# A change to a kernel

A Trainium2 kernel in raw Bass. Each change is traced through the code before it is run; then its result is given, and at the end why.

## The inputs

From the reference program:

~~~python
kernel_name = 'mk_conv_preact_d1_conv_nhwc256_5f45c2'
_drawn_inputs = setup_inputs
def setup_inputs(seed: int = 0):
    np.random.seed(seed)
    _w = jnp.asarray
    def _rec_inputs():
        import jax
        import jax.numpy as jnp
        _gk = jax.random.key(seed)
        x = -8.268e-05 + 0.9999 * jax.random.normal(jax.random.fold_in(_gk, 1), (16, 112, 112, 256), jnp.float32)
        return x
    x = _rec_inputs()
    def _L0_conv_setup():
        import jax, jax.numpy as jnp
        import numpy as np
        @jax.custom_vjp
        def ste_sign(x):
            return jnp.where(x >= 0, jnp.ones((), x.dtype), -jnp.ones((), x.dtype))
        def _ste_fwd(x):
            return (ste_sign(x), x)
        def _ste_bwd(x, g):
            return (g * (jnp.abs(x) <= 1).astype(g.dtype),)
        ste_sign.defvjp(_ste_fwd, _ste_bwd)
        key = jax.random.key(seed)
        k1, k2 = jax.random.split(key)
        x = jax.random.normal(k1, (16, 112, 112, 256), dtype=jnp.float32)
        kernel = jax.random.normal(k2, (3, 3, 256, 1), dtype=jnp.float32) * 0.1
        return {'x': x, 'kernel': kernel}
    _L0_conv_all = _L0_conv_setup()
    _L0_conv_in = {k: v for k, v in _L0_conv_all.items() if k in ('kernel', )}
    del _L0_conv_all
    return {
        "x": x,
        "L0_conv_kernel": _L0_conv_in["kernel"],
    }
def setup_inputs(seed=0):
    import zlib
    import numpy as np
    out = dict(_drawn_inputs(seed))
    spreads = {}
    factors = {}
    for name, (base, spread) in spreads.items():
        noise = np.random.default_rng([zlib.crc32(name.encode()), seed]).standard_normal(out[name].shape)
        drawn = base * np.exp(spread * noise) if base else spread * noise
        out[name] = jnp.asarray(drawn.astype(out[name].dtype))
    for name, factor in factors.items():
        out[name] = (out[name] * factor).astype(out[name].dtype)
    return out
~~~

## The kernel

This version passes the check below.

~~~python
from contextlib import ExitStack
import concourse.bass as bass
from concourse import mybir
F32 = mybir.dt.float32
FP8 = mybir.dt.float8e4
U8 = mybir.dt.uint8
U32 = mybir.dt.uint32
I32 = mybir.dt.int32
ALU = mybir.AluOpType
ACT = mybir.ActivationFunctionType
IMAGES, H, W, C = 16, 112, 112, 256
TAPS = 3
GC = 8
QC = 4
QUADS = GC // QC
HALVES = 2
GROUPS = C // GC
HALF_GROUPS = GROUPS // HALVES
SIDES = 2
SW = W // SIDES
SLOTS = 3
PIECES = 14
CW = SW // PIECES
STORE_LEAD = 4
PAIR = 2
PAIRS = GROUPS // PAIR
HALF_PAIRS = PAIRS // HALVES
PC = PAIR * GC
STEPS = SIDES * PAIRS
SUMS = SIDES * GROUPS
LEAD = 2
BATCHES = ((0, 1), (1, 2), (2, 3), (3, 4), (4, 5), (5, 6), (6, 8), (8, 10), (10, 13), (13, 16))
FLAG_BUFS = 3
FLAG_BYTES = PC * (SW + 1)
CONV_BUFS = 3
MATS = TAPS * GC
FULL = 128
WORD = 4
ROWS = H + TAPS * WORD
GROUP_BYTES = MATS * H + FULL - H
PERIOD = 8
QUARTER = 96
MASK_STEPS = 10
ROUND = 3
def conv_preact(nc: bass.Bass, x: bass.AP, kern: bass.AP, out: bass.AP):
    kern_rows = kern.rearrange("a b c m -> a (b c m)")
    x_rows = x.rearrange("b h w c -> (b h) w c")
    out_rows = out.rearrange("b h w c -> (b h) w c")
    TC = TAPS * C
    LOAD_ROWS = FULL
    with ExitStack() as ctx:
        def sb(name, shape, dt):
            return ctx.enter_context(nc.sbuf_tensor(name, shape, dt))
        def sem(name):
            return ctx.enter_context(nc.semaphore(name))
        slots = sb("slots", [FULL, SLOTS, SW + 1, C], F32)
        bands = sb("bands", [ROWS, HALF_GROUPS * GROUP_BYTES], FP8)
        pattern = sb("pattern", [ROWS, GROUPS, MATS, PERIOD], FP8)
        flags = sb("flags", [ROWS, FLAG_BUFS, FLAG_BYTES], FP8)
        sums = sb("sums", [H, SIDES, GROUPS], F32)
        averager = sb("averager", [H, 1], F32)
        word_mask = sb("word_mask", [ROWS, H // WORD], I32)
        conv = [ctx.enter_context(nc.psum_tensor(f"conv{i}", [FULL, GC * FULL], F32))
                for i in range(CONV_BUFS)]
        averages = [ctx.enter_context(nc.psum_tensor(f"averages{k}", [H, 512], F32))
                    for k in range(2)]
        left_loaded = [sem(f"left_loaded{j}") for j in range(ROUND)]
        edge_loaded = sem("edge_loaded")
        right_loaded = sem("right_loaded")
        stored = [[sem(f"stored{s}_{k}") for k in range(PIECES)] for s in range(SIDES)]
        taps_cleared = sem("taps_cleared")
        taps_loaded = sem("taps_loaded")
        averager_ready = sem("averager_ready")
        mask_step = sem("mask_step")
        pads_ready = sem("pads_ready")
        pattern_step = sem("pattern_step")
        bands_ready = sem("bands_ready")
        edges_saved = sem("edges_saved")
        constants_ready = sem("constants_ready")
        sums_ready = sem("sums_ready")
        averages_ready = sem("averages_ready")
        flags_ready = sem("flags_ready")
        conv_ready = sem("conv_ready")
        added = sem("added")
        TAP_BYTES = PERIOD * TC * 4
        taps = bands[:, 0:TAP_BYTES].bitcast(F32).rearrange("p (x j) -> p x j", x=PERIOD)
        spare_bytes = 4 * (H + H // WORD + PERIOD)
        spare = bands[:, TAP_BYTES:TAP_BYTES + spare_bytes].bitcast(F32)
        place_mask = bands[:, TAP_BYTES + spare_bytes:TAP_BYTES + spare_bytes + PERIOD].bitcast(U8)
        in_band, in_word, in_place = (spare[0:H, 0:H], spare[:, H:H + H // WORD],
                                      spare[:, H + H // WORD:])
        band_words = bands[:, :].bitcast(U32).rearrange("p (g n) -> p g n", g=HALF_GROUPS)
        band_ints = bands[:, :].bitcast(I32).rearrange("p (g n) -> p g n", g=HALF_GROUPS)
        pattern_words = pattern[:, :, :, :].rearrange("p g m b -> p (g m b)").bitcast(U32)
        pattern_ints = pattern[:, :, :, :].rearrange("p g m b -> p g (m b)").bitcast(I32)
        PW = PERIOD // 4
        def slot_of(image, side):
            return (SIDES * image + side) % SLOTS
        def columns(side):
            return slice(side, side + SW)
        def step_of(s):
            side, t = s // PAIRS, s % PAIRS
            return side, (t + HALF_PAIRS * side) % PAIRS
        def step_flags(s):
            return flags[:, s % FLAG_BUFS, :].rearrange("p (q w c) -> p q w c", q=PC // QC, c=QC)
        block = ctx.enter_context(nc.Block())
        @block.sync
        def _(sp):
            def piece(side, k):
                return (slice(side + k * CW, side + (k + 1) * CW),
                        slice(side * SW + k * CW, side * SW + (k + 1) * CW))
            def load(i, side, k):
                rows = LOAD_ROWS if i < IMAGES - 1 else H
                cols, at = piece(side, k)
                landed = (left_loaded[i % ROUND] if side == 0 else edge_loaded if k == 0 else right_loaded)
                sp.dma_start(slots[0:rows, slot_of(i, side), cols, :],
                             x_rows[i * H:i * H + rows, at, :]).then_inc(landed, 16)
            def store(i, side, k):
                cols, at = piece(side, k)
                sp.dma_start(out_rows[i * H:(i + 1) * H, at, :],
                             slots[0:H, slot_of(i, side), cols, :]).then_inc(stored[side][k], 16)
            def turn(i, side, ahead):
                sp.wait_ge(added, STEPS * i + PAIRS * (side + 1))
                for k in range(PIECES + STORE_LEAD):
                    if k < PIECES:
                        store(i, side, k)
                    n = k - STORE_LEAD
                    if n >= 0 and ahead < IMAGES:
                        sp.wait_ge(stored[side][n], 16 * (i + 1))
                        if side == 0 and n + 1 < PIECES:
                            sp.wait_ge(stored[side][n + 1], 16 * (i + 1))
                        load(ahead, 1 - side, n)
            load(0, 0, 0)
            sp.wait_ge(taps_cleared, 2)
            for r in range(PERIOD):
                rows = taps[r:H:PERIOD, :, :]
                for dh_hi, dh_lo in (((0, 0), (1, 2)) if r == PERIOD - 1 else
                                     ((0, 1), (2, 2)) if r == 0 else ((0, 2),)):
                    places = range((r + 1 - dh_lo) % PERIOD, (r + 1 - dh_hi) % PERIOD + 1)
                    src = kern_rows[dh_lo:(dh_hi - 1 if dh_hi else None):-1, :]
                    sp.dma_start(rows[:, places[0]:places[-1] + 1, :],
                                 src.unsqueeze(0).to_broadcast([H // PERIOD, len(places), TC])
                                 ).then_inc(taps_loaded, 16)
            for dh in range(TAPS):
                rows = taps[H + dh * WORD:H + (dh + 1) * WORD, :, :]
                src = kern_rows[dh:dh + 1, :].unsqueeze(0).to_broadcast([WORD, PERIOD, TC])
                sp.dma_start(rows, src).then_inc(taps_loaded, 16)
            for i, side in ((0, 0), (0, 1), (1, 0)):
                for k in range(1 if (i, side) == (0, 0) else 0, PIECES):
                    load(i, side, k)
            for i in range(IMAGES):
                turn(i, 0, i + 1)
                turn(i, 1, i + 2)
            for side in range(SIDES):
                for k in range(PIECES):
                    sp.wait_ge(stored[side][k], 16 * IMAGES)
        @block.gpsimd
        def _(pool):
            nc.gpsimd.memset(taps[:, 0:PERIOD // 2, :], 0.0).then_inc(taps_cleared, 1)
            nc.gpsimd.memset(averager[:, :], 1.0 / (H * W * GC)).then_inc(averager_ready, 1)
            nc.gpsimd.memset(flags[:, :, :], -0.5).then_inc(constants_ready, 1)
            nc.gpsimd.memset(in_band, 255.0)
            nc.gpsimd.memset(in_place, 0.0)
            nc.gpsimd.memset(in_word, 1.0).then_inc(mask_step, 1)
            pool.wait_ge(mask_step, 1)
            nc.gpsimd.affine_select(out=in_band, in_=in_band, compare_op=ALU.is_ge,
                                    fill=0.0, base=1, pattern=[[1, H]], channel_multiplier=-1)
            nc.gpsimd.affine_select(out=in_word[0:H, :], in_=in_word[0:H, :],
                                    compare_op=ALU.is_ge, fill=0.0, base=WORD,
                                    pattern=[[WORD, H // WORD]],
                                    channel_multiplier=-1).then_inc(mask_step, 1)
            pool.wait_ge(mask_step, 2)
            nc.gpsimd.affine_select(out=in_band, in_=in_band, compare_op=ALU.is_ge,
                                    fill=0.0, base=1, pattern=[[-1, H]], channel_multiplier=1)
            nc.gpsimd.affine_select(out=in_word[0:H, :], in_=in_word[0:H, :],
                                    compare_op=ALU.is_ge, fill=0.0, base=1,
                                    pattern=[[-WORD, H // WORD]],
                                    channel_multiplier=1).then_inc(mask_step, 1)
            pool.wait_ge(mask_step, 3)
            last = ROWS - QUARTER - 1
            nc.gpsimd.affine_select(out=in_word[QUARTER:, :], in_=in_word[QUARTER:, :],
                                    compare_op=ALU.not_equal, fill=0.0,
                                    base=-(H - QUARTER) * FULL, pattern=[[1, H // WORD]],
                                    channel_multiplier=FULL).then_inc(mask_step, 1)
            pool.wait_ge(mask_step, 4)
            nc.gpsimd.affine_select(out=in_word[QUARTER:, :], in_=in_word[QUARTER:, :],
                                    compare_op=ALU.not_equal, fill=0.0,
                                    base=-last * FULL - (H // WORD - 1), pattern=[[1, H // WORD]],
                                    channel_multiplier=FULL).then_inc(mask_step, 1)
            pool.wait_ge(mask_step, 5)
            nc.gpsimd.tensor_copy(word_mask[:, :], in_word).then_inc(mask_step, 1)
            for k in range(TAPS + 1):
                pool.wait_ge(mask_step, 6 + k)
                nc.gpsimd.affine_select(out=in_place[QUARTER:, :], in_=in_place[QUARTER:, :],
                                        compare_op=ALU.not_equal, fill=255.0,
                                        base=QUARTER - H + WORD * (1 - k), pattern=[[-1, PERIOD]],
                                        channel_multiplier=1).then_inc(mask_step, 1)
            pool.wait_ge(mask_step, MASK_STEPS)
            pool.wait_ge(pattern_step, 5 + TAPS)
            def build(g):
                dst = band_ints[:, g % HALF_GROUPS, 0:MATS * H // 4].rearrange(
                    "p (m a b) -> p m a b", m=MATS, b=PW)
                src = pattern_ints[:, g, :].rearrange("p (m b) -> p m b", b=PW)
                src = src.unsqueeze(2).to_broadcast([ROWS, MATS, H // PERIOD, PW])
                msk = word_mask[:, :].rearrange("p (a b) -> p a b", b=PW)
                msk = msk.unsqueeze(1).to_broadcast([ROWS, MATS, H // PERIOD, PW])
                nc.gpsimd.tensor_tensor(dst, src, msk, ALU.mult).then_inc(bands_ready, 1)
            def image(i):
                for side in range(SIDES):
                    for t in range(HALF_PAIRS):
                        pool.wait_ge(conv_ready, i * STEPS + side * PAIRS + t + 1)
                        for k in range(PAIR):
                            build((1 - side) * HALF_GROUPS + t * PAIR + k)
            for g in range(HALF_GROUPS):
                build(g)
            image(0)
            with pool.Fori(0, (IMAGES - 1) // ROUND) as r:
                for j in range(ROUND):
                    image(r * ROUND + j + 1)
        @block.scalar
        def _(act):
            def side_sums(i, j, side):
                if i is not None:
                    act.wait_ge(averages_ready, i * len(BATCHES))
                for g in range(GROUPS):
                    here = slots[0:H, slot_of(j, side), columns(side), g * GC:(g + 1) * GC]
                    nc.scalar.activation(here, here, ACT.Copy, accum_out=sums[:, side, g:g + 1]
                                         ).then_inc(sums_ready, 1)
            def image(i, j, round_, after_first=True):
                act.wait_ge(left_loaded[j], 16 * PIECES * (round_ + 1))
                side_sums(i if after_first else None, j, 0)
                act.wait_ge(edge_loaded, 16 * (i + 1))
                act.wait_ge(sums_ready, i * SUMS + GROUPS)
                left, right = slot_of(j, 0), slot_of(j, 1)
                nc.scalar.copy(slots[0:H, right, 0, :], slots[0:H, left, SW - 1, :])
                nc.scalar.copy(slots[0:H, left, SW, :], slots[0:H, right, 1, :]
                               ).then_inc(edges_saved, 1)
                act.wait_ge(right_loaded, 16 * (PIECES - 1) * (i + 1))
                act.wait_ge(edges_saved, i + 1)
                side_sums(None, j, 1)
            image(0, 0, 0, after_first=False)
            with act.Fori(0, (IMAGES - 1) // ROUND) as r:
                for j in range(ROUND):
                    image(r * ROUND + j + 1, (j + 1) % ROUND, r + (j + 1) // ROUND)
        @block.tensor
        def _(pe):
            pe.wait_ge(averager_ready, 1)
            pe.wait_ge(constants_ready, 1)
            pe.wait_ge(pads_ready, 1)
            def side_averages(i, b, side):
                first, end = BATCHES[b]
                these = slice(first * PAIR, end * PAIR)
                pe.wait_ge(sums_ready, i * SUMS + (GROUPS + PAIR * end if side else GROUPS))
                average = nc.tensor.matmul(averages[b % 2][:, these],
                                           averager[:, :].to_broadcast([H, H]),
                                           sums[:, side, these],
                                           start=side == 0, stop=side == SIDES - 1)
                if side == SIDES - 1:
                    average.then_inc(averages_ready, 1)
            def batch_averages(i, b):
                pe.wait_ge(flags_ready, i * STEPS + BATCHES[b - 2][1])
                for side in range(SIDES):
                    side_averages(i, b, side)
            def first_averages(i, after_first):
                if after_first:
                    pe.wait_ge(flags_ready, i * STEPS)
                for side in range(SIDES):
                    for b in range(LEAD):
                        side_averages(i, b, side)
            def channel(sums_to, moving, g, c, side):
                for dw in (1, 0, 2):
                    at = g * GROUP_BYTES + (dw * GC + c) * H
                    lo = max(0, 1 - dw - side)
                    hi = min(SW, SW + 2 - dw - side)
                    off = dw - 1 + side
                    product = nc.tensor.matmul(sums_to[:, lo:hi], bands[:, at:at + FULL],
                                               moving[:, lo + off:hi + off],
                                               start=dw == 1, stop=dw == 2)
                return product
            def step(i, s, after_first):
                side, q = step_of(s)
                built = HALF_GROUPS * (SIDES * i + 1)
                if s % PAIRS >= HALF_PAIRS:
                    pe.wait_ge(bands_ready, built + HALF_GROUPS * side
                               + PAIR * (q % HALF_PAIRS + 1))
                elif s < HALF_PAIRS and not after_first:
                    pe.wait_ge(bands_ready, PAIR * (q + 1))
                pe.wait_ge(flags_ready, i * STEPS + s + 1)
                if s >= CONV_BUFS:
                    pe.wait_ge(added, i * STEPS + s + 1 - CONV_BUFS)
                elif after_first:
                    pe.wait_ge(added, i * STEPS)
                pe.nop(nofuse=True)
                sums_to = conv[s % CONV_BUFS][:, :].rearrange("p (c w) -> p c w", c=PC)
                for c in range(PC):
                    product = channel(sums_to[:, c, :], step_flags(s)[:, c // QC, :, c % QC],
                                      q % HALF_PAIRS * PAIR + c // GC, c % GC, side)
                product.then_inc(conv_ready, 1)
            def image(i, after_first=True):
                first_averages(i, after_first)
                for s in range(STEPS):
                    step(i, s, after_first)
                    for b, (first, _) in enumerate(BATCHES):
                        if first == s + LEAD:
                            batch_averages(i, b)
            image(0, after_first=False)
            with pe.Fori(0, (IMAGES - 1) // ROUND) as r:
                for j in range(ROUND):
                    image(r * ROUND + j + 1)
        @block.vector
        def _(dve):
            nc.vector.memset(taps[:, PERIOD // 2:, :], 0.0).then_inc(taps_cleared, 1)
            dve.wait_ge(taps_loaded, 16 * (PERIOD + 2 + TAPS))
            nc.vector.tensor_scalar(taps[:, :, :], taps[:, :, :], 0.0, 4.0,
                                    ALU.is_ge, ALU.mult).then_inc(pattern_step, 1)
            dve.wait_ge(mask_step, MASK_STEPS)
            nc.vector.tensor_reduce(in_place[0:H, :], in_band.rearrange("p (a x) -> p x a", x=PERIOD),
                                    mybir.AxisListType.X, ALU.add).then_inc(pattern_step, 1)
            dve.wait_ge(pattern_step, 2)
            nc.vector.tensor_copy(place_mask[:, :], in_place).then_inc(pattern_step, 1)
            for dw in range(TAPS):
                nc.vector.tensor_scalar(
                    pattern[:, :, dw * GC:(dw + 1) * GC, :],
                    taps[:, :, dw * C:(dw + 1) * C].rearrange("p x (g c) -> p g c x", c=GC),
                    2.0, None, ALU.subtract, saturate=False).then_inc(pattern_step, 1)
            dve.wait_ge(pattern_step, 3 + TAPS)
            words = pattern_words.rearrange("p (n b) -> p n b", b=PW)
            places = place_mask[:, :].bitcast(U32).unsqueeze(1).to_broadcast(
                [ROWS, GROUPS * MATS, PW])
            nc.vector.tensor_tensor(words, places, words, ALU.bitwise_and).then_inc(pattern_step, 1)
            pads = band_words[:, :, MATS * H // 4:]
            nc.vector.memset(pads, 0).then_inc(pads_ready, 1)
            dve.wait_ge(pads_ready, 1)
            dve.nop(nofuse=True).then_inc(pattern_step, 1)
            def flag(i, j, s):
                side, q = step_of(s)
                for b, (first, end) in enumerate(BATCHES):
                    if first == q and side == 0:
                        dve.wait_ge(averages_ready, i * len(BATCHES) + b + 1)
                        dve.nop(nofuse=True)
                    if first <= q < end:
                        means = averages[b % 2][:, q * PAIR:(q + 1) * PAIR]
                means = means.unsqueeze(1).unsqueeze(3).to_broadcast([H, SW + 1, PAIR, GC])
                src = slots[0:H, slot_of(j, side), :, q * PC:(q + 1) * PC]
                nc.vector.tensor_tensor(step_flags(s)[0:H].rearrange("p q w c -> p w q c"), src,
                                        means, ALU.is_ge, saturate=False
                                        ).then_inc(flags_ready, 1)
            def add(i, j, s):
                side, q = step_of(s)
                dve.wait_ge(conv_ready, i * STEPS + s + 1)
                here = slots[0:H, slot_of(j, side), columns(side), q * PC:(q + 1) * PC]
                result = conv[s % CONV_BUFS][0:H, :].rearrange("p (c w) -> p w c", c=PC)
                nc.vector.tensor_tensor(here, here, result[:, 0:SW, :],
                                        ALU.add).then_inc(added, 1)
            def image(i, j):
                dve.wait_ge(edges_saved, i + 1)
                for s in range(LEAD):
                    flag(i, j, s)
                add(i, j, 0)
                flag(i, j, LEAD)
                for s in range(1, STEPS):
                    if s + LEAD < STEPS:
                        flag(i, j, s + LEAD)
                    add(i, j, s)
            dve.wait_ge(constants_ready, 1)
            image(0, 0)
            with dve.Fori(0, (IMAGES - 1) // ROUND) as r:
                for j in range(ROUND):
                    image(r * ROUND + j + 1, (j + 1) % ROUND)
def kernel(x, L0_conv_kernel):
    import numpy as np
    import concourse.bacc as bacc
    from concourse.bass_utils import run_bass_kernel_spmd
    nc = bacc.Bacc("TRN2", target_bir_lowering=False, num_devices=1, dynamic_dma_scratch_size=1024)
    arrays = {"x_dram": np.ascontiguousarray(x), "kern_dram": np.ascontiguousarray(L0_conv_kernel)}
    ins = [nc.dram_tensor(n, a.shape, mybir.dt.from_np(a.dtype), kind="ExternalInput").ap()
           for n, a in arrays.items()]
    out = nc.dram_tensor("out_dram", x.shape, F32, kind="ExternalOutput").ap()
    conv_preact(nc, *ins, out)
    r = run_bass_kernel_spmd(nc, [arrays], core_ids=[0])
    return r.results[0]["out_dram"]
~~~

## The check

Each version is built for the chip and then run in the instruction-level simulator with its race detector on. The run must end, and the outputs must be finite and agree with the reference within bounds. A version can fail by a data race, a semaphore race, a deadlock, NaN or inf, wrong values, a read of memory that it has not written, or a refusal by the build. The simulator fills memory that was never written with NaN and refuses most reads of bytes that still belong to an earlier tile. The race detector takes semaphore waits and drains, with what follows from them, as order. Queue order serves between TensorE's matmuls and transposes, except in the row-tile case below; on another engine it does not order a compute instruction's write after an earlier compute instruction's read, whatever the distance. It also counts as data races, when nothing orders them, two engines on one PSUM bank and 32-partition quadrant, reads included; two matmuls from different row tiles of one tiling mode into one bank and quadrant; and two Pool instructions in which different Q7 cores both read or both write the same 16 partitions, the cores being counted from each operand's start partition. A wait on an engine's compute instruction covers its earlier compute instructions. Most reads of SBUF or PSUM bytes last written under another tensor's name are refused, padding included.

## Change 1, to the kernel above

~~~diff
--- before.py
+++ after.py
@@ -22,6 +22,7 @@
 PIECES = 14
 CW = SW // PIECES
 STORE_LEAD = 4
+NEAR_END = (PIECES - 3, PIECES - 2)
 PAIR = 2
 PAIRS = GROUPS // PAIR
 HALF_PAIRS = PAIRS // HALVES
@@ -66,6 +67,7 @@
                     for k in range(2)]
         left_loaded = [sem(f"left_loaded{j}") for j in range(ROUND)]
         edge_loaded = sem("edge_loaded")
+        near_end = {k: sem(f"near_end{k}") for k in NEAR_END}
         right_loaded = sem("right_loaded")
         stored = [[sem(f"stored{s}_{k}") for k in range(PIECES)] for s in range(SIDES)]
         taps_cleared = sem("taps_cleared")
@@ -112,7 +114,8 @@
             def load(i, side, k):
                 rows = LOAD_ROWS if i < IMAGES - 1 else H
                 cols, at = piece(side, k)
-                landed = (left_loaded[i % ROUND] if side == 0 else edge_loaded if k == 0 else right_loaded)
+                landed = (left_loaded[i % ROUND] if side == 0 else edge_loaded if k == 0 else
+                          near_end[k] if k in NEAR_END else right_loaded)
                 sp.dma_start(slots[0:rows, slot_of(i, side), cols, :],
                              x_rows[i * H:i * H + rows, at, :]).then_inc(landed, 16)
             def store(i, side, k):
@@ -235,7 +238,9 @@
                 nc.scalar.copy(slots[0:H, right, 0, :], slots[0:H, left, SW - 1, :])
                 nc.scalar.copy(slots[0:H, left, SW, :], slots[0:H, right, 1, :]
                                ).then_inc(edges_saved, 1)
-                act.wait_ge(right_loaded, 16 * (PIECES - 1) * (i + 1))
+                act.wait_ge(right_loaded, 16 * (PIECES - 1 - len(NEAR_END)) * (i + 1))
+                for k in NEAR_END:
+                    act.wait_ge(near_end[k], 16 * (i + 1))
                 act.wait_ge(edges_saved, i + 1)
                 side_sums(None, j, 1)
             image(0, 0, 0, after_first=False)
@@ -296,7 +301,15 @@
                     product = channel(sums_to[:, c, :], step_flags(s)[:, c // QC, :, c % QC],
                                       q % HALF_PAIRS * PAIR + c // GC, c % GC, side)
                 product.then_inc(conv_ready, 1)
+            def exercise(i):
+                pe.wait_ge(flags_ready, i * STEPS)
+                for k in NEAR_END:
+                    pe.wait_ge(near_end[k], 16 * (i + 1))
+                    nc.tensor.matmul(averages[0][:, :], averager[:, :].to_broadcast([H, H]),
+                                     averager[:, :].to_broadcast([H, 512]), start=True, stop=True)
             def image(i, after_first=True):
+                if after_first:
+                    exercise(i)
                 first_averages(i, after_first)
                 for s in range(STEPS):
                     step(i, s, after_first)
~~~

### Trace

1. The diff, hunk by hunk.
 - Constant `NEAR_END = (PIECES - 3, PIECES - 2)` = (11, 12).
 - Two new semaphores, `near_end[11]` and `near_end[12]`.
 - `load`: side-1 pieces 11 and 12 increment `near_end[k]` instead of `right_loaded`.
 - Scalar `image`: the `right_loaded` threshold drops by two pieces, and two waits on `near_end[k]` are added before the side-1 sums.
 - Tensor queue: new `exercise(i)`, with a wait on `flags_ready`, then twice a wait on `near_end[k]` and a matmul from `averager` into all of `averages[0]`.
 - Tensor `image`: calls `exercise(i)` before `first_averages` when `after_first`, so for images 1 to 15.

2. Counts of the split. Side 1 has pieces 0..13. Piece 0 goes to `edge_loaded`, 11 and 12 to `near_end`, and 1..10 with 13 to `right_loaded`: 11 pieces. The new threshold is `16 * (14 - 1 - 2) * (i + 1)` = 176(i+1). Image 0 gives 176, image 7 gives 1408, image 15 gives 2816, each what the DMAs supply. Each `near_end[k]` receives 16 per image, and the wait is 16, 128 and 256 for the same images. In `load`, side 0 is tested first, so left pieces 11 and 12 still go to `left_loaded`.

3. Does the right half remain fully covered before it is read? Pieces 11 and 12 fill columns 45..48 and 49..52 of the right slot. The scalar engine waits on `edge_loaded`, copies the edges, then waits on `right_loaded` and both `near_end` before `side_sums(None, j, 1)`. The edge copy reads only right column 1, which piece 0 wrote. The vector engine reads the right slot after `averages_ready`; those averages include side 1, whose `sums_ready` threshold is `i * SUMS + (GROUPS + PAIR * end)`. The chain passes through the scalar waits, so the coverage is complete.

4. Can increments from two images meet one wait? The Trainium skill's DMA page warns that two DMAs in flight on one semaphore may fill a count before either has landed. The next load on `near_end[k]` is `load(i + 1, 1, k)`, issued in `turn(i, 0, i + 1)` after `added >= 32i + 16`. Those 16 adds follow the side-0 flags, which wait for all ten batches of averages, the last needing all 32 side-1 sums plus side 0's. These sums follow the scalar wait `near_end[k] >= 16 * (i + 1)`. So piece k of image i has landed and that wait is passed before the next DMA is issued. The same argument holds for the reduced `right_loaded`.

5. The second waiter is the tensor queue. Its wait for image i comes before every matmul of image i, and `load(i + 1, 1, k)` needs adds of image i, which need `conv_ready` from those matmuls. Its wait is thus also passed before the next increments. Image 0 has no tensor wait; for image 1 the value 32 is met only by loads 0 and 1, already ordered. No clear of these semaphores exists.

6. Can the new tensor wait block for ever? For i = 1 it needs `load(1, 1, 11)` and `load(1, 1, 12)`, issued in `turn(0, 0, 1)` after `added >= 16` and the side-0 stores. The adds are of image 0, whose matmuls are already earlier on the tensor queue. In general `load(i, 1, k)` needs `added >= 32(i-1) + 16` and stores `stored[0][n]` and `stored[0][n + 1]` at 16i, all belonging to image i-1. For image 15 the issuing turn is `turn(14, 0, 15)`, where `ahead < IMAGES` holds. SP meets these loads before `turn(i - 1, 1, i + 1)`, which itself waits for `added >= 32i`, also image i-1. No edge leads back to `exercise(i)`.

7. The wait `flags_ready >= i * STEPS`: `image` on the vector queue issues flags 0, 1, then 2, then 3..31, which is 32 per image, equal to `STEPS`. All flags of image i-1 come from matmuls and averages earlier on the tensor queue, so the wait is satisfiable: 32 for image 1, 224 for image 7, 480 for image 15.

8. Does the 512-column write destroy averages still wanted? Side-1 flags re-read `averages[0]` columns without a fresh wait, so old columns matter until the last flag. `exercise(i)` waits for all 32 flags of image i-1 first, and only the flags read this tensor. Remaining vector adds read `conv`, at most. Conv tensors are 1024 fp32 = 4 KiB, two banks each, six banks; the two averages are one bank each, eight in total. A late add and the new matmul touch different banks, so no PSUM bank conflict.

9. Next users of bank 0. `first_averages` writes batch 0, side 0 with `start=True`, then batch 1 in the other bank, then side 1 with `start=False`. On the PSUM page's rule, `start` clears bits over the bank and overwrites the named columns, so 2 columns are set and side 1 adds to them. Batches 2, 4, 6, 8 each start anew at their own columns. Every one of the 32 columns is rewritten for image i before its flag reads it: batch b's first flag waits `averages_ready >= 10i + b + 1`. The leftover `exercise` values in columns 32..511 are never read. No group is open at image start, because each batch closes with side 1.

10. Tensor-to-tensor order: both new matmuls and the batch averages use 112 contraction rows from partition 0, hence one row tile, and matmuls complete in program order by the Trainium skill's TensorE page. The vector engine's wait on a later `averages_ready` therefore covers the overwritten `exercise` results.

11. Operand legality. Stationary is `averager` broadcast to [112, 112], as in `side_averages`. Moving is the same [112, 1] fp32 broadcast to [112, 512]; 512 is the moving limit. Output is [112, 512] fp32 = 2048 bytes, one bank exactly. `averager` is written by the Pool memset under its own name, and the tensor queue waits `averager_ready >= 1` at the start. Its value 1/(112·112·8) is finite, so no NaN arises. No SBUF is added.

12. Is the missing `nop(nofuse=True)` a hazard? In `step` the stationary `bands` is itself rewritten, so early weight loading would matter. Here both inputs are constant since the start, so an early weight load reads unchanged bytes; only the output write needs the flags wait, and that precedes the first matmul on the in-order queue.

13. Resources. Semaphores: 3 + 1 + 1 + 28 + 14 = 47, plus 2 gives 49. Side-0 sums and the band builds have unchanged waits. The loop expressions in `i` take the same form as the existing waits.

14. Weighing: the riskiest access is the full-bank write to `averages[0]`, closed by `pe.wait_ge(flags_ready, i * STEPS)`; the new semaphore counts are closed by the all-batches dependence of step 4. The extra matmuls are dead work that delays image i's first averages but changes no value. The forecast is that the version passes.

Verdict before the run: it passes the check (chance of passing: 93 in 100).

### Result

The version passed the check.

## Why change 1 passed

A near version failed with a semaphore race:

~~~text
SemaphoreRace: PE (I-4055) waits for semaphore $104 right_loaded >= 384, which can be met by SP (I-120) (incremented it to 224), SP (I-124) (incremented it to 240), SP (I-128) (incremented it to 256), SP (I-132) (incremented it to 272), SP (I-136) (incremented it to 288), SP (I-140) (incremented it to 304), SP (I-144) (incremented it to 320), SP (I-148) (incremented it to 336), SP (I-152) (incremented it to 352), SP (I-155) (incremented it to 368), SP (I-158) (incremented it to 384) and also by SP (I-120) (incremented it to 224), SP (I-124) (incremented it to 240), SP (I-128) (incremented it to 256), SP (I-132) (incremented it to 272), SP (I-136) (incremented it to 288), SP (I-140) (incremen [cut]
~~~

From that version to this one:

~~~diff
--- before.py
+++ after.py
@@ -23,4 +23,5 @@
 CW = SW // PIECES
 STORE_LEAD = 4
+NEAR_END = (PIECES - 3, PIECES - 2)
 PAIR = 2
 PAIRS = GROUPS // PAIR
@@ -67,4 +68,5 @@
         left_loaded = [sem(f"left_loaded{j}") for j in range(ROUND)]
         edge_loaded = sem("edge_loaded")
+        near_end = {k: sem(f"near_end{k}") for k in NEAR_END}
         right_loaded = sem("right_loaded")
         stored = [[sem(f"stored{s}_{k}") for k in range(PIECES)] for s in range(SIDES)]
@@ -113,5 +115,6 @@
                 rows = LOAD_ROWS if i < IMAGES - 1 else H
                 cols, at = piece(side, k)
-                landed = (left_loaded[i % ROUND] if side == 0 else edge_loaded if k == 0 else right_loaded)
+                landed = (left_loaded[i % ROUND] if side == 0 else edge_loaded if k == 0 else
+                          near_end[k] if k in NEAR_END else right_loaded)
                 sp.dma_start(slots[0:rows, slot_of(i, side), cols, :],
                              x_rows[i * H:i * H + rows, at, :]).then_inc(landed, 16)
@@ -236,5 +239,7 @@
                 nc.scalar.copy(slots[0:H, left, SW, :], slots[0:H, right, 1, :]
                                ).then_inc(edges_saved, 1)
-                act.wait_ge(right_loaded, 16 * (PIECES - 1) * (i + 1))
+                act.wait_ge(right_loaded, 16 * (PIECES - 1 - len(NEAR_END)) * (i + 1))
+                for k in NEAR_END:
+                    act.wait_ge(near_end[k], 16 * (i + 1))
                 act.wait_ge(edges_saved, i + 1)
                 side_sums(None, j, 1)
@@ -299,6 +304,6 @@
             def exercise(i):
                 pe.wait_ge(flags_ready, i * STEPS)
-                for k in range(2, 0, -1):
-                    pe.wait_ge(right_loaded, 16 * (PIECES - 1) * (i + 1) - 16 * k)
+                for k in NEAR_END:
+                    pe.wait_ge(near_end[k], 16 * (i + 1))
                     nc.tensor.matmul(averages[0][:, :], averager[:, :].to_broadcast([H, H]),
                                      averager[:, :].to_broadcast([H, 512]), start=True, stop=True)
~~~

The easiest break is a wait on part of what is in flight. In the near version `exercise` waited for `right_loaded` at `16 * (PIECES - 1) * (i + 1) - 16 * k`. For image 1 that is 384 and then 400, out of a full 416. Thirteen loads share the semaphore, so 384 asks for eleven of them without saying which. The message reports exactly this: `PE (I-4055) waits for semaphore $104 right_loaded >= 384`, with SP increments from 224 to 384 as one way to meet it. The rest of the list is cut.

Here pieces 11 and 12 increment their own `near_end[k]`, and both queues wait for `16 * (i + 1)`, the full count. The remaining `right_loaded` is awaited only at `16 * (PIECES - 1 - len(NEAR_END)) * (i + 1)`, again everything issued.

The next image's load cannot join in. It is issued after `added` reaches 32i + 16, and those adds depend on all ten batches of averages, hence on every side-1 sum behind the scalar waits.

The deciding rule is in the message, and the Trainium skill's DMA page supports it: completion is not FIFO, and DMAs in flight together on one semaphore can fill each other's count. The full-bank write to `averages[0]` is kept safe by `pe.wait_ge(flags_ready, i * STEPS)`.

On a chip. No chip run of this version is shown, and a pass in the simulator leaves that open.

The trace in hindsight. The forecast was right. Steps 2 and 4 decided it: every wait asks for the full issued count, and the next load on the same semaphore is ordered after the scalar wait; step 5 does the same for the tensor wait.

Step 9 is false in "Every one of the 32 columns is rewritten for image i". The even batches put only pairs 0, 2, 4, 6, 7, 10, 11 and 12 into `averages[0]`, which is 16 columns; the other 16 are rewritten in `averages[1]`. Its "leftover" range, "columns 32..511", therefore omits 16 columns of `averages[0]` that also keep `exercise` values. No flag reads them there, since `averages[b % 2]` picks the other tensor, so the conclusion stands.

The pass settles the checker's view of the omitted `nop` and the bank-wide overwrite.

To carry over. When a wait is added for progress partway through a set of DMAs, check whether its value is the full count of everything issued on that semaphore, apart from increments ordered after the wait or after the increments it counts. If it is not, look for a separate semaphore on the pieces awaited, and check that the increments of their next use are ordered after each wait or after the increments it counts.
